# A change to a kernel

A Trainium2 kernel in raw Bass. Each change is traced through the code before it is run; then its result is given, and at the end why.

## The inputs

From the reference program:

~~~python
kernel_name = 'mk_adaln_d1_jaxref_r8_70c74a'
_drawn_inputs = setup_inputs
def setup_inputs(seed: int=0):
    np.random.seed(seed)
    _w = jnp.asarray
    def _L0_attn_setup():
        import math
        import jax, jax.numpy as jnp
        import numpy as np
        HEADS = 16
        key = jax.random.key(seed)
        k1, k2, k3, k4, k5 = jax.random.split(key, 5)
        B, S, D = (2, 256, 128)
        return {'x': jax.random.normal(k1, (B, S, D), dtype=jnp.float32), 'Wqkv': jax.random.normal(k2, (3 * D, D), dtype=jnp.float32) * (1.0 / math.sqrt(D)), 'bqkv': jax.random.normal(k3, (3 * D,), dtype=jnp.float32) * 0.02, 'Wo': jax.random.normal(k4, (D, D), dtype=jnp.float32) * (1.0 / math.sqrt(D)), 'bo': jax.random.normal(k5, (D,), dtype=jnp.float32) * 0.02}
    _L0_attn_in = _L0_attn_setup()
    def _L0_ffn_setup():
        import jax, jax.numpy as jnp
        import numpy as np
        K_TOP = 2
        key = jax.random.key(seed)
        k1, k2, k3 = jax.random.split(key, 3)
        B, S, H, E = (4, 256, 128, 8)
        hidden_states = jax.random.normal(k1, (B, S, H), dtype=jnp.float32)
        router_w = jax.random.normal(k2, (E, H), dtype=jnp.float32) * 0.02
        expert_weights = jax.random.normal(k3, (E, H, H), dtype=jnp.float32) * 0.02
        return {'hidden_states': hidden_states, 'router_w': router_w, 'expert_weights': expert_weights}
    _L0_ffn_in = _L0_ffn_setup()
    _L0_c = _w((lambda *s: np.random.randn(*s).astype(np.float32) * 0.05)(4, 128))
    _L0_wmod = _w((lambda *s: np.random.randn(*s).astype(np.float32) * 0.05)(128, 6 * 128) * 128 ** (-0.5))
    _d = {'L0_attn_x': _L0_attn_in['x'], 'L0_attn_Wqkv': _L0_attn_in['Wqkv'], 'L0_attn_bqkv': _L0_attn_in['bqkv'], 'L0_attn_Wo': _L0_attn_in['Wo'], 'L0_attn_bo': _L0_attn_in['bo'], 'L0_ffn_router_w': _L0_ffn_in['router_w'], 'L0_ffn_expert_weights': _L0_ffn_in['expert_weights'], 'L0_c': _L0_c, 'L0_wmod': _L0_wmod}
    _x0 = _d['L0_attn_x']
    _d['L0_attn_x'] = jax.random.normal(jax.random.fold_in(jax.random.key(seed), 1), (4, 1024, 128), dtype=_x0.dtype)
    del _x0
    return _d
def setup_inputs(seed=0):
    import zlib
    import numpy as np
    out = dict(_drawn_inputs(seed))
    spreads = {}
    factors = {'L0_attn_bqkv': 26.499, 'L0_attn_bo': 8.0}
    for name, (base, spread) in spreads.items():
        noise = np.random.default_rng([zlib.crc32(name.encode()), seed]).standard_normal(out[name].shape)
        drawn = base * np.exp(spread * noise) if base else spread * noise
        out[name] = jnp.asarray(drawn.astype(out[name].dtype))
    for name, factor in factors.items():
        out[name] = (out[name] * factor).astype(out[name].dtype)
    return out
~~~

## The kernel

This version passes the check below. Parts that the changes do not touch are left out, as marked.

~~~python
from contextlib import ExitStack
import concourse.bass as bass
from concourse import mybir
ALU = mybir.AluOpType
ACT = mybir.ActivationFunctionType
AX = mybir.AxisListType
F32 = mybir.dt.float32
F32R = mybir.dt.float32r
U32 = mybir.dt.uint32
I32 = mybir.dt.int32
P = 128
HEADS = 16
# ... lines 13 to 19 left out
def reached(eng, sem, count):
    if not isinstance(count, int) or count > 0:
        eng.wait_ge(sem, count)
# ... lines 23 to 27 left out
def spread(ap, axis, n):
    ap = ap.unsqueeze(axis)
    shape = list(ap.shape)
    shape[axis] = n
    return ap.broadcast_to(shape)
def adaln_block(nc, x, Wqkv, bqkv, Wo, bo, router_w, expert_w, c, wmod, out):
    B, S, D = x.shape
    hd = D // HEADS
    J = HEADS
    R = S // HEADS
    G = P // R
    T = B * S // P
    TB = S // P
    NE = router_w.shape[0]
    TOK = R * J
    KT = TOK // P
    HALF = TOK // 2
    JH = J // 2
# ... lines 46 to 48 left out
    PIECES = ((0, 2), (2, 4), (4, 6), (6, 8))
# ... lines 50 to 55 left out
    with ExitStack() as ctx:
        def sb(name, shape, dt=F32):
            return ctx.enter_context(nc.sbuf_tensor(name, shape, dt))
        def sem(name):
            return ctx.enter_context(nc.semaphore(name))
        x_all = sb("x_all", [P, T, D])
        out_all = sb("out_all", [P, T, D])
        ident = sb("ident", [P, P])
# ... lines 64 to 118 left out
        attn = sb("attn", [P, 8, R])
# ... lines 120 to 122 left out
        valsT = sb("valsT", [P, P])
# ... lines 124 to 126 left out
        moments2 = sb("moments2", [P, 2])
        var_eps2 = sb("var_eps2", [P, 1])
        rstd2 = sb("rstd2", [P, 1])
# ... lines 130 to 143 left out
        pair_w = sb("pair_w", [P, 2])
        pair_pw = sb("pair_pw", [P, 2])
        bias_w = sb("bias_w", [P, 1])
        coef0 = sb("coef0", [P, NE])
        coef1 = sb("coef1", [P, NE])
        coef = sb("coef", [P, NE])
        weighted = sb("weighted", [P, 2, NE, D])
# ... lines 151 to 159 stand in the diff
        ps_side = ctx.enter_context(nc.psum_tensor("ps_side", [P, 512], F32))
        x_first, x_early, x_rest, c_loaded, wmod_loaded, w_loaded, bqkv_loaded, small_loaded, experts_loaded = (
# ... lines 162 to 168 stand in the diff
        dve_consts = sem("dve_consts")
        setup_dve, setup_pe, setup_act, bv_ready = sem("setup_dve"), sem("setup_pe"), sem("setup_act"), sem("bv_ready")
        experts_are_gated = sem("experts_are_gated")
        names = """
            stats1_done moments1_done var1_done rstd1_done xhat_done xhatT_done hT_done qk_ps_done v_ps_done
            qkT_done qk_hi_done qk_parts_done values_done
            squares_done norms_done norm_max_done normT_done norm_top_done bounded_done
            attn_saved sums_inv_done valsT_done attn_proj_done x_gated_done x1_done
            stats2_done moments2_done var2_done rstd2_done x1hat_done x1hatT_done h2T_done logits_done
# ... lines 178 to 184 stand in the diff
        probs_ready = [[sem(f"probs_ready_{k}_{g}") for g in range(G)] for k in range(KT)]
        pv_done = [sem(f"pv_done_{k}") for k in range(KT)]
        experts_done = [sem(f"experts_done_{n}") for n in range(4)]
        weighted_done = [sem(f"weighted_done_{n}") for n in range(4)]
        M_PE, M_DVE = G * KT + 1, G * KT + 3 + 2 * G
        m_scores, m_taken = sem("m_scores"), sem("m_taken")
        def tiles(eng, tile):
# ... lines 192 to 199 left out
        def slot(k, g):
            return 2 if g == 0 else k % 2
        def plus(eng, t, n):
            return t + n if isinstance(t, int) else eng.snap(t + n)
        def times(eng, t, n):
            return t * n if isinstance(t, int) else eng.to_reg(t * n)
        def batch_of(eng, t):
# ... lines 207 to 215 stand in the diff
            reached(eng, q_loaded, loaded_before)
            for h in range(2):
                rows = qk_parts[h * R:(h + 1) * R, 0].bitcast(F32).rearrange("p a (g r) -> p a g r", g=G)
                for place, a in enumerate((0, 1, 0)):
                    if 3 * h + place not in copies:
                        continue
                    eng.dma_start(q_scr[h, :, place].rearrange("g p r -> p g r"), rows[:, a]).then_inc(q_written, 16)
        def read_q(eng, n1, parity, stacks=range(4)):
            q_count, scores_before = times(eng, n1, 96), times(eng, plus(eng, n1, -2), 1)
            reached(eng, scores_ready[KT - 1][G - 1], scores_before)
            reached(eng, q_written, q_count)
            for g in range(G):
# ... lines 228 to 234 left out
        def store(eng, y1, y):
# ... lines 236 to 238 left out
            if isinstance(y, int):
                eng.dma_start(dst, src).then_inc(out_stored, 16)
            else:
                eng.dma_start(dst.rearrange("t p d -> p t d"), src).then_inc(out_stored, 16)
        def write_attn(eng, w1, rows):
            loaded_before = times(eng, plus(eng, w1, -1), 32)
            reached(eng, ev["attn_saved"], w1)
            reached(eng, a_loaded, loaded_before)
            for n in rows:
                g, h, q = n // 2, n % 2, 32 * n
                eng.dma_start(a_scr[8 * h:8 * h + 8, :, g, :].rearrange("j m r -> m j r"), attn[q:q + hd + 1]).then_inc(a_written, 16)
        block = ctx.enter_context(nc.Block())
        @block.sync
        def _(sp):
            sp.dma_start(c_in[:], c).then_inc(c_loaded, 16)
            sp.dma_start(wmod_in[:, 0:2 * D], wmod[:, 0:2 * D]).then_inc(wmod_loaded, 16)
            sp.dma_start(x_all[:, 0:1, :], x_tiles[:, 0:1, :]).then_inc(x_first, 16)
            sp.dma_start(wqkv_in[:], Wqkv.rearrange("(k p) i -> p k i", p=P)).then_inc(w_loaded, 16)
            bias_parts = bqkv.rearrange("(h i c d o) -> c h d i o", h=2, c=3, d=hd, o=1)
            for h in range(2):
                sp.dma_start(bqk_cols[h * R:(h + 1) * R, 0:1], bias_parts[0, h], allow_slow_non_contiguous=True).then_inc(bias_cols_loaded, 16)
            sp.dma_start(bqk_cols[:, 1:2], bqkv.rearrange("(j c d o) -> c d j o", c=3, d=hd, o=1)[1],
                         allow_slow_non_contiguous=True).then_inc(bias_cols_loaded, 16)
            sp.dma_start(bqkv_rows[:], bqkv.partition_broadcast(P)).then_inc(bqkv_loaded, 16)
            sp.dma_start(x_all[:, 1:4, :], x_tiles[:, 1:4, :]).then_inc(x_early, 16)
            sp.dma_start(wmod_in[:, 2 * D:6 * D], wmod[:, 2 * D:6 * D]).then_inc(wmod_loaded, 16)
            sp.dma_start(wo_in[:], Wo).then_inc(small_loaded, 16)
            sp.dma_start(router_in[:], router_w).then_inc(small_loaded, 16)
            sp.dma_start(bo_rows[:], bo.partition_broadcast(P)).then_inc(small_loaded, 16)
            def write_k(n1):
# ... lines 269 to 272 left out
                for g in range(G):
                    sp.dma_start(k_scr[g].rearrange("a p r -> p a r"), src[:, :, g * R:(g + 1) * R]).then_inc(k_written, 16)
            def read_k(n1, parity):
# ... lines 276 to 278 left out
                for g in range(G):
                    rows = k_scr[g].rearrange("a (d j) r -> (a d) (j r)", d=hd)
                    for h in range(2):
                        p0 = 64 * g + 32 * h
                        sp.dma_start(key_stack[p0:p0 + 32, parity].bitcast(F32).rearrange("p j r -> p (j r)"),
                                     spread(rows, 1, 2)).then_inc(k_loaded, 16)
            def prologue():
# ... lines 286 to 289 left out
                sp.dma_start(experts_in[:], expert_w.rearrange("e h o -> h e o")).then_inc(experts_loaded, 16)
# ... lines 291 to 293 left out
            def read_attn(w1):
                vals_before = times(sp, plus(sp, w1, -1), 1)
                written = times(sp, w1, 64)
                reached(sp, a_written, written)
                reached(sp, ev["valsT_done"], vals_before)
                rows = a_scr.rearrange("j m g r -> j m (g r)")
                sp.dma_start(sums[:], rows[:, hd:hd + 1].broadcast_to([J, hd, P])).then_inc(a_loaded, 16)
                sp.dma_start(attnT[:], rows[:, 0:hd]).then_inc(a_loaded, 16)
            def tile(t, parity, before, after):
                if before:
                    read_attn(t)
                if after >= 2:
                    n1 = plus(sp, t, 3)
                    write_k(n1)
                    write_q(sp, n1)
                    read_k(n1, parity)
                    read_q(sp, n1, parity)
# ... lines 311 to 318 stand in the diff
        @block.gpsimd
        def _(pool):
            g = nc.gpsimd
            g.memset(ident[:], 0.0).then_inc(ident0, 1)
            pool.wait_ge(ident0, 1)
            g.affine_select(out=ident[:], in_=ident[:], compare_op=ALU.not_equal, fill=1.0, base=0,
                            pattern=[[-1, P]], channel_multiplier=1).then_inc(ident_ready, 1)
            for e in range(NE):
# ... lines 327 to 330 left out
            def rstd(u1, stats, var_eps, out_, done_in, done_var, done_out):
                reached_apart(pool, ev[done_in], u1, x_rest, 16)
                g.tensor_scalar(var_eps[:], stats[:, 1:2], EPS, 1.0, ALU.add, ALU.mult).then_inc(ev[done_var], 1)
                reached(pool, ev[done_var], u1)
                g.tensor_tensor(out_[:], var_eps[:], minus_half[:], ALU.pow).then_inc(ev[done_out], 1)
            def squares_of_tile(u1):
                reached(pool, ev["qkT_done"], u1)
                flat, src = squares[:].rearrange("p c t -> p (c t)"), qkT[:].rearrange("p c t -> p (c t)")
                g.tensor_tensor(flat, src, src, ALU.mult).then_inc(ev["squares_done"], 1)
# ... lines 340 to 344 left out
            def gated_x(y, y1):
# ... lines 346 to 352 left out
                g.tensor_tensor(dst, src, bias, ALU.add).then_inc(ev["x_gated_done"], 1)
            def router_tail(y1):
                reached_apart(pool, ev["pair_w_done"], y1, x_rest, 16)
                g.tensor_scalar(coef0[:], expert_ids[:], top_idf[:, 0:1], pair_w[:, 0:1], ALU.is_equal, ALU.mult)\
                    .then_inc(ev["coef0_done"], 1)
                g.tensor_scalar(coef1[:], expert_ids[:], top_idf[:, 1:2], pair_w[:, 1:2], ALU.is_equal, ALU.mult)\
                    .then_inc(ev["coef1_done"], 1)
            def router_coef(y1):
# ... lines 361 to 364 left out
                g.tensor_tensor(coef[:], coef0[:], coef1[:], ALU.add).then_inc(ev["coef_done"], 1)
            def mix_eight(y1, ring):
                reached(pool, weighted_done[2], y1)
                reached(pool, weighted_done[3], y1)
                g.tensor_tensor(mix4[:], weighted[:, ring, 0:4, :], weighted[:, ring, 4:8, :], ALU.add).then_inc(ev["mix4_done"], 1)
                reached(pool, ev["mix4_done"], y1)
                g.tensor_tensor(mix2[:], mix4[:, 0:2, :], mix4[:, 2:4, :], ALU.add).then_inc(ev["mix2_done"], 1)
            def mix_two(y, y1, ring):
                reached(pool, ev["mix2_done"], y1)
                g.tensor_tensor(mixed[:], mix2[:, 0, :], mix2[:, 1, :], ALU.add).then_inc(ev["mixed_done"], 1)
                reached(pool, ev["mixed_done"], y1)
                reached(pool, ev["base_done"], y1)
                if isinstance(y, int):
                    g.tensor_tensor(out_all[:, y, :], base[:, ring, :], mixed[:], ALU.add).then_inc(ev["out_done"], 1)
                else:
                    g.tensor_tensor(out_all[:, bass.ds(y, 1), :], base[:, ring:ring + 1, :],
                                    mixed[:].rearrange("p (a d) -> p a d", a=1), ALU.add).then_inc(ev["out_done"], 1)
            def tile(t, parity, before, after, past=0):
# ... lines 383 to 395 left out
                if past < 4 <= before:
                    mix_two(plus(pool, t, -4), plus(pool, t, -3), parity)
# ... lines 398 to 401 left out
            rstd(1, moments1, var_eps1, rstd1, "moments1_done", "var1_done", "rstd1_done")
            squares_of_tile(1)
            for n1 in (2, 3):
                rstd(n1, moments1, var_eps1, rstd1, "moments1_done", "var1_done", "rstd1_done")
            squares_of_tile(2)
            tiles(pool, body)
            router_tail(T - 2)
# ... lines 409 to 423 stand in the diff
            nc.scalar.activation(c_exp[:], cT[:], ACT.Exp, scale=-1.0).then_inc(setup_act, 1)
            def router(y1):
                reached(act, ev["logits0_done"], y1)
                nc.scalar.activation(router_exp[:], logits0[:], ACT.Exp).then_inc(ev["router_exp_done"], 1)
            def tile(t, parity, before, after):
                t1 = plus(act, t, 1)
                for k in range(KT):
                    for g in range(G):
                        reached(act, scores_ready[k][g], t1)
                        reached(act, pv_done[(k - RING) % KT], t if k < RING else t1)
                        nc.scalar.activation(probs[:, k % RING, g, :], ps_scores[:, slot(k, g), :], ACT.Exp, scale=SCALE)\
                            .then_inc(probs_ready[k][g], 1)
                        if before and 5 <= k * G + g < 9:
                            write_attn(act, t, (k * G + g - 5,))
                        if after == 0 and k == KT - 1 and g == 0:
                            router(t - 1)
                    if k == 0 and before >= 3:
                        router(plus(act, t, -2))
                    if k == 3 and before == 0:
                        read_q(act, 2, 1)
                if before == 4:
                    store(act, plus(act, t, -3), plus(act, t, -4))
# ... lines 446 to 479 stand in the diff
        @block.tensor
        def _(pe):
            def keep_warm(n, dst=ps_scores[:, 0, 0:P]):
                for _ in range(n):
                    nc.tensor.matmul(dst, ident[:], ident[:], start=True, stop=True)
            def modulation(chunk):
                return nc.tensor.matmul(ps_attn[:, chunk * B:(chunk + 1) * B], wmod_in[:, chunk * D:(chunk + 1) * D],
                                        siluT[:], start=True, stop=True)
            def setup_first():
                pe.wait_ge(ident_ready, 1)
                keep_warm(2)
                pe.wait_ge(c_loaded, 16)
                nc.tensor.transpose(ps_attn[:, 0:B], c_in[:], ident[0:B, 0:B]).then_inc(setup_pe, 1)
                keep_warm(2)
                pe.wait_ge(w_loaded, 16)
                for k in range(3):
                    mm = nc.tensor.transpose(ps_scores[:, 2, k * P:(k + 1) * P], wqkv_in[:, k, :], ident[:])
                mm.then_inc(setup_pe, 1)
# ... lines 498 to 502 left out
            def setup_columns():
# ... lines 504 to 509 left out
                nc.tensor.transpose(ps_attn[:, 2 * P:3 * P], wo_in[:], ident[:]).then_inc(setup_pe, 1)
            def setup_gates(k):
                pe.wait_ge(setup_dve, SETUP_COLUMNS)
                for b in range(B):
                    mm = nc.tensor.matmul(ps_side[:, b * D:(b + 1) * D], gate_cols[:, k * B + b:k * B + b + 1].broadcast_to([P, P]),
                                          ident[:], start=True, stop=True)
                mm.then_inc(setup_pe, 1)
            def a_transpose(z1):
                reached(pe, ev["xhat_done"], z1)
                nc.tensor.transpose(ps_side[:, 0:P], xhat[:], ident[:]).then_inc(ev["xhatT_done"], 1)
            def a_project_qk(n1, ring):
                reached(pe, ev["hT_done"], n1)
                for c in range(2):
                    mm = nc.tensor.matmul(ps_side[:, c * P:(c + 1) * P], wqkT[:, c, :], hT[:, ring, :], start=True, stop=True)
                mm.then_inc(ev["qk_ps_done"], 1)
            def a_project_v(u1, ring, col):
                for n in range(G):
                    for odd in range(2):
                        mm = nc.tensor.matmul(ps_side[odd * R:(odd + 1) * R, col + n * R:col + (n + 1) * R],
                                              hT[:, ring, n * R:(n + 1) * R], wvT[:, odd].rearrange("p k d -> p (k d)"),
                                              start=True, stop=True)
                mm.then_inc(ev["v_ps_done"], 1)
            def a_norms(ps, n1):
                reached(pe, ev["squares_done"], n1)
                for n in range(2):
                    mm = nc.tensor.matmul(ps[:, n * J:(n + 1) * J], squares[:, n, :], head_sum[:, n, :], start=True, stop=True)
                mm.then_inc(ev["norms_done"], 1)
            def a_normT(ps, u1):
                reached(pe, ev["norm_max_done"], u1)
                nc.tensor.matmul(ps, norm_max[:].broadcast_to([P, P]), ident_r[:], start=True, stop=True).then_inc(ev["normT_done"], 1)
            def exact_maxima(t, parity):
# ... lines 541 to 543 left out
                for n in range(G * KT):
# ... lines 545 to 548 left out
                    for hh in range(2):
                        mm = nc.tensor.matmul(ps_scores[:, n % 2, hh * HALF:(hh + 1) * HALF],
# ... lines 551 to 553 left out
                    mm.then_inc(m_scores, 1)
                reached(pe, m_taken, taken0 + (1 + G * KT + 3))
                for g in range(G):
                    for k in range(KT):
                        p0 = 64 * g + 32 * (k // 4)
                        mm = nc.tensor.matmul(ps_scores[p0:p0 + 2, g, (k % 4) * P:(k % 4 + 1) * P],
                                              max_parts[:, g * KT + k, :], ident[:], start=True, stop=True,
                                              tile_position=(0, p0))
                mm.then_inc(m_scores, 1)
                reached(pe, m_taken, taken0 + (1 + M_DVE))
            def scores(t, t1, parity, k, exact):
# ... lines 565 to 568 left out
                for g in range(G):
                    for h in range(2):
                        p0 = 64 * g + 32 * h
                        out_ = ps_scores[:, slot(k, g), h * HALF:(h + 1) * HALF]
                        mm = nc.tensor.matmul(out_, key_stack[p0:p0 + 32, parity, 2 * k:2 * k + 2, :].rearrange("p j r -> p (j r)"),
                                              query_stack[p0:p0 + 32, parity, :, :].rearrange("p i r -> p (i r)"),
                                              start=True, stop=not exact, tile_position=(p0, 0))
                        if exact:
                            mm = nc.tensor.matmul(out_, ones[p0:p0 + 2, :], max_rows[p0:p0 + 2, :],
                                                  start=False, stop=True, tile_position=(p0, 0))
                    if exact or h == 1:
                        mm.then_inc(scores_ready[k][g], 1)
            def weigh(t, t1, parity, k):
                if k == 0:
                    reached(pe, ev["attn_saved"], t)
                    reached(pe, ev["values_done"], t1)
                for g in range(G):
                    reached(pe, probs_ready[k][g], t1)
                    for h in range(2):
                        q = 32 * (2 * g + h)
                        mm = nc.tensor.matmul(ps_attn[q:q + 32, :], values[:, parity, g, k, :],
                                              probs[:, k % RING, g, h * HALF:(h + 1) * HALF],
                                              start=(k == 0), stop=(k == KT - 1), tile_position=(0, q))
                mm.then_inc(pv_done[k], 1)
            def c_project(ps, y1, b):
                reached_apart(pe, ev["valsT_done"], y1, setup_dve, SETUP_ALL)
                rhs = wo_gated[:, b, :] if isinstance(b, int) else wo_gated[:, bass.ds(b, 1), :].rearrange("p a d -> p (a d)")
                nc.tensor.matmul(ps[:, 0:P], valsT[:], rhs, start=True, stop=True).then_inc(ev["attn_proj_done"], 1)
            def c_transpose(ps, y1):
                reached(pe, ev["x1hat_done"], y1)
                nc.tensor.transpose(ps[:, 0:P], x1hat[:], ident[:]).then_inc(ev["x1hatT_done"], 1)
            def c_logits(ps, y1, ring):
                reached(pe, ev["h2T_done"], y1)
                nc.tensor.matmul(ps[:, P:P + NE], h2T[:, ring, :], routerT[:], start=True, stop=True)\
                    .then_inc(ev["logits_done"], 1)
            def c_experts(ps, y, b, ring, piece):
                e0, e1 = PIECES[piece]
                if piece == 0:
                    pe.wait_ge(experts_are_gated, min(y + 1, B) if isinstance(y, int) else B)
                if isinstance(b, int):
                    rhs = experts_gated[:, b, e0:e1, :].rearrange("p e d -> p (e d)")
                else:
                    rhs = experts_gated[:, bass.ds(b, 1), e0:e1, :].rearrange("p a e d -> p (a e d)")
                nc.tensor.matmul(ps[:, 4 * P - (e1 - e0) * D:4 * P], h2T[:, ring, :], rhs, start=True, stop=True)\
                    .then_inc(experts_done[piece], 1)
# ... lines 614 to 687 left out
            def tile(t, parity, before, after):
# ... lines 689 to 701 left out
                for k in range(0, KT, 2):
# ... lines 703 to 710 left out
                    if k == 4:
# ... lines 712 to 714 left out
                        side2(ps_side, at, batch, parity, before, after, 0)
                    if k == 6:
                        drained2(at, before, after, 0)
                        side3(ps_side, at, batch, parity, before, after, 0)
                    with pe.If(flag == 0):
                        between_sides(at, parity, before, k + 1, True)
                    with pe.Else():
                        between_sides(at, parity, before, k + 1, False)
            def finish():
# ... lines 724 to 763 stand in the diff
            a_project_qk(1, 0)
            a_project_v(1, 0, 2 * P)
            setup_columns()
            reached(pe, ev["qkT_done"], 1)
            reached(pe, ev["values_done"], 1)
            pe.wait_ge(dve_consts, 2)
            a_norms(ps_scores[:, 1, 0:2 * J], 1)
            a_normT(ps_scores[:, 1, HALF:HALF + P], 1)
# ... lines 772 to 779 left out
        def _(dve):
# ... lines 781 to 794 left out
            def a_xhat(z, z1):
# ... lines 796 to 799 left out
                v.tensor_scalar(dst, src, moments1[:, 0:1], rstd1[:], ALU.subtract, ALU.mult).then_inc(ev["xhat_done"], 1)
# ... lines 801 to 807 left out
            def a_qk(n1):
                reached(dve, ev["qk_ps_done"], n1)
                v.tensor_tensor(qkT[:], ps_side[:, 0:2 * P].rearrange("p (c t) -> p c t", c=2), spread(bqk_cols[:], 2, P),
                                ALU.add).then_inc(ev["qkT_done"], 1)
# ... lines 812 to 825 left out
            def a_norm_max(ps, n1):
                reached(dve, ev["norms_done"], n1)
                v.tensor_reduce(norm_max[:], ps, AX.X, ALU.max).then_inc(ev["norm_max_done"], 1)
# ... lines 829 to 834 left out
            def exact_maxima(t, t1, parity):
                reached_apart(dve, ev["bounded_done"], t1, x_first, 16)
                is_bounded = dve.value_load(bounded_int[0:1, parity, :], min_val=0, max_val=1)
                with dve.If(is_bounded == 0):
                    scores0, taken0 = plus(dve, t, 0) * M_PE, plus(dve, t, 0) * M_DVE
                    for n in range(G * KT):
                        reached(dve, m_scores, scores0 + (n + 1))
                        v.tensor_reduce(row_max[:, n:n + 1], ps_scores[:, n % 2, :], AX.X, ALU.max).then_inc(m_taken, 1)
                    reached(dve, m_taken, taken0 + (1 + G * KT))
                    v.tensor_scalar(max_neg[:], row_max[:], -1.0, None, ALU.mult)
                    v.tensor_scalar(max_hi[:], row_max[:], -1.0, None, ALU.mult).then_inc(m_taken, 1)
# ... lines 846 to 849 left out
                    for g in range(G):
                        for h in range(2):
                            rows = slice(64 * g + 32 * h, 64 * g + 32 * h + 2)
                            v.tensor_copy(max_rows[rows, :], ps_scores[rows, g, 0:HALF]).then_inc(m_taken, 1)
                with dve.Else():
                    dve.sem_inc(m_taken, M_DVE)
            def c_save(y1):
# ... lines 857 to 859 left out
                v.tensor_copy(attn[:].rearrange("p j r -> p (j r)"), ps_attn[:]).then_inc(ev["attn_saved"], 1)
            def c_vals(y1):
                loaded = times(dve, y1, 32)
                reached(dve, a_loaded, loaded)
                v.reciprocal(sums_inv[:], sums[:]).then_inc(ev["sums_inv_done"], 1)
                reached(dve, ev["sums_inv_done"], y1)
                v.tensor_tensor(valsT[:], attnT[:], sums_inv[:], ALU.mult).then_inc(ev["valsT_done"], 1)
            def c_x1(ps, y1, ring):
                reached(dve, ev["attn_proj_done"], y1)
                reached(dve, ev["x_gated_done"], y1)
                v.tensor_tensor(x1[:, ring, :], ps[:, 0:P], x_gated[:], ALU.add).then_inc(ev["x1_done"], 1)
                reached(dve, ev["x1_done"], y1)
                v.bn_stats(stats2[:], x1[:, ring, :]).then_inc(ev["stats2_done"], 1)
                reached_apart(dve, ev["stats2_done"], y1, x_rest, 16)
                v.bn_aggr(moments2[:], stats2[:]).then_inc(ev["moments2_done"], 1)
            def c_x1hat(y1, ring):
                reached(dve, ev["rstd2_done"], y1)
                reached(dve, ev["moments2_done"], y1)
                v.tensor_scalar(x1hat[:], x1[:, ring, :], moments2[:, 0:1], rstd2[:], ALU.subtract, ALU.mult)\
                    .then_inc(ev["x1hat_done"], 1)
            def c_h2T(ps, y, y1, ring):
                experts_before = plus(dve, y1, -2)
                reached(dve, ev["x1hatT_done"], y1)
                reached(dve, experts_done[3], experts_before)
                v.tensor_scalar(h2T[:, ring, :], ps[:, 0:P], mod_col(y, 3), mod_col(y, 2), ALU.mult, ALU.add)\
                    .then_inc(ev["h2T_done"], 1)
            def c_logits(ps, y1):
                logits = ps[:, P:P + NE]
                reached_apart(dve, ev["logits_done"], y1, x_rest, 16)
                v.max(top_logits[:], logits).then_inc(ev["top_logits_done"], 1)
                reached(dve, ev["top_logits_done"], y1)
                v.tensor_scalar(logits0[:], logits, top_logits[:, 0:1], None, ALU.subtract).then_inc(ev["logits0_done"], 1)
            def c_router_top(y1):
# ... lines 893 to 908 left out
                v.tensor_scalar(pair_eps[:], pair_sum[:], TOP_EPS, None, ALU.add).then_inc(ev["pair_eps_done"], 1)
            def c_router_weights(y1):
                reached(dve, ev["pair_eps_done"], y1)
                v.reciprocal(pair_inv[:], pair_eps[:]).then_inc(ev["pair_inv_done"], 1)
                reached(dve, ev["pair_inv_done"], y1)
                reached(dve, ev["top_idf_done"], y1)
                v.tensor_scalar(pair_w[:], top_p[:, 0:2], pair_inv[:], None, ALU.mult).then_inc(ev["pair_w_done"], 1)
            def c_router_base(y, y1, ring):
                reached(dve, ev["pair_w_done"], y1)
                v.tensor_tensor(pair_pw[:], top_p[:, 0:2], pair_w[:], ALU.mult).then_inc(ev["pair_pw_done"], 1)
                reached(dve, ev["pair_pw_done"], y1)
                v.tensor_tensor(bias_w[:], pair_pw[:, 0:1], pair_pw[:, 1:2], ALU.add).then_inc(ev["bias_w_done"], 1)
# ... lines 921 to 925 left out
                v.scalar_tensor_tensor(out=base[:, ring, :], in0=gate, scalar=bias_w[:], in1=x1[:, ring, :], op0=ALU.mult,
                                       op1=ALU.add).then_inc(ev["base_done"], 1)
            def c_weigh(ps, y1, ring, piece):
                e0, e1 = PIECES[piece]
                mix_before = plus(dve, y1, -2)
                reached(dve, experts_done[piece], y1)
                if piece == 0:
                    reached(dve, ev["coef_done"], y1)
                    reached(dve, ev["mix4_done"], mix_before)
                v.tensor_tensor(weighted[:, ring, e0:e1, :],
                                ps[:, 4 * P - (e1 - e0) * D:4 * P].rearrange("p (e d) -> p e d", d=D),
                                spread(coef[:, e0:e1], 2, D), ALU.mult).then_inc(weighted_done[piece], 1)
# ... lines 938 to 969 left out
            def tile(banks, t, parity, before, after, past):
# ... lines 971 to 1015 left out
                if after >= 0 and before:
                    c_vals(t)
                written3(at, before, after, past)
                if after >= 2:
                    a_norm_max(banks[3][:, P + NE:P + NE + 2 * J], at[3])
                if after >= 3:
                    a_hT(at[3], at[4], 1 - parity)
                if past < 2 <= before:
                    c_logits(banks[3], at[-1])
                if past < 3 <= before:
                    c_weigh(banks[3], at[-2], 1 - parity, 1)
                if after == 0:
# ... lines 1028 to 1079 stand in the diff
                return v.tensor_scalar(dst, src, float(k % 2), None, ALU.add)
            def prologue():
                a_hT(0, 1, 0)
                dve.wait_ge(bias_cols_loaded, 16 * 3)
                reached(dve, ev["v_ps_done"], 1)
                a_qk(1)
                a_qk_parts(0, 1)
# ... lines 1087 to 1089 left out
                a_norm_max(ps_scores[:, 1, 0:2 * J], 1)
# ... lines 1091 to 1102 left out
            def head_sums():
# ... lines 1104 to 1106 left out
                v.tensor_reduce(head_rows[:, 1], ident[:].rearrange("p (d j) -> p j d", d=hd), AX.X, ALU.add).then_inc(dve_consts, 1)
# ... lines 1108 to 1180 left out
~~~

## The check

Each version is built for the chip and then run in the instruction-level simulator with its race detector on. The run must end, and the outputs must be finite and agree with the reference within bounds. A version can fail by a data race, a semaphore race, a deadlock, NaN or inf, wrong values, a read of memory that it has not written, or a refusal by the build. The simulator fills memory that was never written with NaN and refuses most reads of bytes that still belong to an earlier tile.

## Change 1, to the kernel above

~~~diff
--- before.py
+++ after.py
@@ -151,9 +151,9 @@
         mix4 = sb("mix4", [P, 4, D])
         mix2 = sb("mix2", [P, 2, D])
         mixed = sb("mixed", [P, D])
-        tail_pairs = sb("tail_pairs", [P, 2, 2, D])
-        tail_four = sb("tail_four", [P, 2, D])
-        tail_sum = sb("tail_sum", [P, D])
+        coef_last = sb("coef_last", [P, NE])
+        last_inv = sb("last_inv", [R, 2 * G, JH])
+        last_rows = sb("last_rows", [R, 2 * G, JH, hd])
         base = sb("base", [P, 2, D])
         ps_scores = ctx.enter_context(nc.psum_tensor("ps_scores", [P, SLOTS, TOK], F32))
         ps_attn = ctx.enter_context(nc.psum_tensor("ps_attn", [P, 512], F32))
@@ -162,7 +162,7 @@
             sem("x_first"), sem("x_early"), sem("x_rest"), sem("c_loaded"), sem("wmod_loaded"), sem("w_loaded"), sem("bqkv_loaded"),
             sem("small_loaded"), sem("experts_loaded"))
         bias_cols_loaded = sem("bias_cols_loaded")
-        out_stored, out_last = sem("out_stored"), sem("out_last")
+        out_stored = sem("out_stored")
         k_written, q_written, k_loaded, q_loaded = sem("k_written"), sem("q_written"), sem("k_loaded"), sem("q_loaded")
         a_written, a_loaded = sem("a_written"), sem("a_loaded")
         ident0, ident_ready, pool_consts = sem("ident0"), sem("ident_ready"), sem("pool_consts")
@@ -178,7 +178,7 @@
             top_logits_done logits0_done router_exp_done router_sum_done router_inv_done router_p_done top_p_done top_id_done
             top_idf_done pair_sum_done pair_eps_done pair_inv_done pair_w_done pair_pw_done bias_w_done
             coef0_done coef1_done coef_done
-            tail_mix_done base_done mix4_done mix2_done mixed_done out_done
+            attn_half_saved last_rowsT_done last_inv_done last_rows_done last_valsT_done experts_summed base_done mix4_done mix2_done mixed_done out_done
         """.split()
         ev = {n: sem(n) for n in names}
         scores_ready = [[sem(f"scores_ready_{k}_{g}") for g in range(G)] for k in range(KT)]
@@ -207,9 +207,14 @@
             return t // TB if isinstance(t, int) else eng.snap(t // TB, min_val=0, max_val=B - 1)
         def tail_bank(n):
             return ps_scores[:, n // 2, (n % 2) * HALF:(n % 2 + 1) * HALF]
-        TAIL_BANKS = {(T - 4, 2): 0, (T - 4, 3): 1, (T - 3, 0): 2, (T - 3, 1): 3, (T - 3, 2): 4, (T - 3, 3): 5,
-                      (T - 2, 0): 0, (T - 2, 1): 1, (T - 2, 2): 2, (T - 2, 3): 3,
-                      (T - 1, 0): 4, (T - 1, 1): 5, (T - 1, 2): 0, (T - 1, 3): 1}
+        TAIL_BANKS = {(T - 4, 2): 0, (T - 4, 3): 1, (T - 3, 0): 2, (T - 3, 1): 3, (T - 3, 2): 0, (T - 3, 3): 1,
+                      (T - 2, 0): 2, (T - 2, 1): 3, (T - 2, 2): 0, (T - 2, 3): 1, (T - 1, 1): 2, (T - 1, 2): 3, (T - 1, 3): 0}
+        LAST_ROWS = ps_scores[0:R, 2, :].rearrange("r (i n m) -> r n i m", i=JH, n=2 * G)
+        def tail_piece(y, piece):
+            return ps_side if (y, piece) == (T - 1, 0) else tail_bank(TAIL_BANKS[y, piece])
+        def tail_sum(y):
+            place = (y - (T - 4)) // 2
+            return tail_bank(4 + y % 2)[:, place * D:(place + 1) * D]
         def write_q(eng, n1, copies=range(6)):
             loaded_before = times(eng, plus(eng, n1, -1), 64)
             reached(eng, ev["qk_parts_done"], n1)
@@ -311,8 +316,6 @@
             prologue()
             sp.dma_start(x_all[:, 4:T, :], x_tiles[:, 4:T, :]).then_inc(x_rest, 16)
             tiles(sp, tile)
-            write_attn(sp, T, (2, 3))
-            read_attn(T)
             for y in range(T - 4, T - 1):
                 store(sp, y + 1, y)
             sp.wait_ge(out_stored, 16 * T)
@@ -409,15 +412,9 @@
             rstd(T - 1, moments2, var_eps2, rstd2, "moments2_done", "var2_done", "rstd2_done")
             router_coef(T - 2)
             gated_x(T - 1, T)
-            mix_eight(T - 3, 0)
-            mix_two(T - 4, T - 3, 0)
+            rstd(T, moments2, var_eps2, rstd2, "moments2_done", "var2_done", "rstd2_done")
             router_tail(T - 1)
             router_coef(T - 1)
-            rstd(T, moments2, var_eps2, rstd2, "moments2_done", "var2_done", "rstd2_done")
-            mix_eight(T - 2, 1)
-            mix_two(T - 3, T - 2, 1)
-            mix_eight(T - 1, 0)
-            mix_two(T - 2, T - 1, 0)
         @block.scalar
         def _(act):
             act.wait_ge(setup_dve, SETUP_CT)
@@ -446,34 +443,38 @@
             write_q(act, 1, (0, 1, 2, 3))
             read_q(act, 1, 0, (0, 1, 2))
             def weigh(y, piece):
-                y1, ring, ps, (e0, e1) = y + 1, y % 2, tail_bank(TAIL_BANKS[y, piece]), PIECES[piece]
+                y1, ring, ps, (e0, e1) = y + 1, y % 2, tail_piece(y, piece), PIECES[piece]
+                factors = coef_last if y == T - 1 else coef
                 reached(act, experts_done[piece], y1)
                 reached(act, ev["coef_done"], y1)
-                reached(act, ev["mix4_done"], y1 - 2)
+                if y < T - 2:
+                    reached(act, ev["mix4_done"], y1 - 2)
+                else:
+                    reached(act, ev["experts_summed"], y - (T - 3))
                 for e in range(e0, e1):
                     ins = nc.scalar.activation(weighted[:, ring, e, :], ps[:, 4 * P - (e1 - e) * D:4 * P - (e1 - e - 1) * D], ACT.Copy,
-                                               scale=coef[:, e:e + 1])
+                                               scale=factors[:, e:e + 1])
                 ins.then_inc(weighted_done[piece], 1)
             def save():
                 reached(act, pv_done[KT - 1], T)
                 reached(act, a_written, 64 * (T - 1))
-                nc.scalar.activation(attn[:].rearrange("p j r -> p (j r)"), ps_attn[:], ACT.Copy).then_inc(ev["attn_saved"], 1)
+                nc.scalar.activation(attn[:, 0:4].rearrange("p j r -> p (j r)"), ps_attn[:, 0:4 * R], ACT.Copy)\
+                    .then_inc(ev["attn_half_saved"], 1)
             def store_last():
-                reached(act, out_last, 1)
+                reached(act, ev["out_done"], T)
                 act.dma_start(out_tiles[T - 1], out_all[:, T - 1, :]).then_inc(out_stored, 16)
             tiles(act, tile)
             save()
-            write_attn(act, T, (0, 1))
             weigh(T - 4, 2)
             weigh(T - 4, 3)
             weigh(T - 3, 0)
             weigh(T - 3, 1)
             weigh(T - 3, 2)
+            weigh(T - 3, 3)
             router(T - 1)
-            weigh(T - 3, 3)
+            router(T)
             for piece in range(4):
                 weigh(T - 2, piece)
-            router(T)
             weigh(T - 1, 2)
             weigh(T - 1, 3)
             store_last()
@@ -724,40 +725,61 @@
                 for k in (KT - 2, KT - 1):
                     weigh(T - 1, T, 1, k)
                 def experts(y, piece):
-                    c_experts(tail_bank(TAIL_BANKS[y, piece]), y, y // TB, y % 2, piece)
+                    c_experts(tail_piece(y, piece), y, y // TB, y % 2, piece)
+                def sum_experts(y):
+                    for piece in range(4):
+                        reached(pe, weighted_done[piece], y + 1)
+                    for e in range(NE):
+                        mm = nc.tensor.matmul(tail_sum(y), ident[:], weighted[:, y % 2, e, :], start=(e == 0), stop=(e == NE - 1))
+                    mm.then_inc(ev["experts_summed"], 1)
                 reached(pe, weighted_done[1], T - 3)
                 c_project(ps_side, T - 1, (T - 2) // TB)
                 experts(T - 4, 2)
                 experts(T - 4, 3)
+                reached(pe, ev["attn_half_saved"], 1)
+                for i in range(JH):
+                    if i == 4:
+                        reached(pe, ev["attn_saved"], T)
+                    mm = nc.tensor.transpose(ps_scores[0:R, 2, i * P:(i + 1) * P], attn[:, i, :], ident[:])
+                mm.then_inc(ev["last_rowsT_done"], 1)
                 experts(T - 3, 0)
                 experts(T - 3, 1)
+                reached(pe, ev["last_rows_done"], 1)
+                for g in range(G):
+                    mm = nc.tensor.transpose(ps_attn[:, 3 * P + g * R:3 * P + (g + 1) * R],
+                                             last_rows[:, 2 * g:2 * g + 2].rearrange("r h i d -> r (h i d)"), ident[0:R, 0:R])
+                mm.then_inc(ev["last_valsT_done"], 1)
                 c_transpose(ps_side[:, P:2 * P], T - 1)
-                experts(T - 3, 2)
-                experts(T - 3, 3)
+                c_project(ps_attn, T, (T - 1) // TB)
                 c_logits(ps_side[:, P:3 * P], T - 1, 0)
                 reached(pe, weighted_done[2], T - 3)
+                experts(T - 3, 2)
+                reached(pe, weighted_done[3], T - 3)
+                experts(T - 3, 3)
+                sum_experts(T - 4)
+                reached(pe, weighted_done[0], T - 2)
                 experts(T - 2, 0)
-                reached(pe, weighted_done[3], T - 3)
+                keep_warm(2, tail_bank(5)[:, 2 * P:3 * P])
+                c_transpose(ps_attn[:, P:2 * P], T)
+                reached(pe, weighted_done[1], T - 2)
                 experts(T - 2, 1)
-                reached(pe, weighted_done[0], T - 2)
-                experts(T - 2, 2)
-                reached(pe, weighted_done[1], T - 2)
-                experts(T - 2, 3)
-                reached(pe, weighted_done[3], T - 2)
-                keep_warm(4, tail_bank(5)[:, 0:P])
-                reached(pe, ev["attn_saved"], T)
-                c_project(ps_attn, T, (T - 1) // TB)
-                keep_warm(5, tail_bank(5)[:, 0:P])
-                c_transpose(ps_attn[:, P:2 * P], T)
                 c_logits(ps_attn[:, P:3 * P], T, 1)
                 reached(pe, weighted_done[2], T - 2)
+                experts(T - 2, 2)
+                reached(pe, weighted_done[3], T - 2)
+                experts(T - 2, 3)
+                sum_experts(T - 3)
                 experts(T - 1, 0)
-                reached(pe, weighted_done[3], T - 2)
+                reached(pe, weighted_done[0], T - 1)
                 experts(T - 1, 1)
-                reached(pe, weighted_done[0], T - 1)
+                reached(pe, weighted_done[1], T - 1)
                 experts(T - 1, 2)
-                reached(pe, weighted_done[1], T - 1)
+                reached(pe, weighted_done[2], T - 1)
                 experts(T - 1, 3)
+                reached(pe, ev["out_done"], T - 3)
+                sum_experts(T - 2)
+                reached(pe, ev["out_done"], T - 2)
+                sum_experts(T - 1)
             setup_first()
             a_transpose(1)
             pe.wait_ge(setup_dve, SETUP_WQKV)
@@ -1028,52 +1050,66 @@
                     c_router_top(t - 1)
                     c_router_weights(t - 1)
                     c_router_base(t - 2, t - 1, parity)
-            def c_coef(y1):
-                reached(dve, weighted_done[3], y1 - 1)
-                reached(dve, ev["pair_w_done"], y1)
+            def save_half():
+                reached(dve, pv_done[KT - 1], T)
+                reached(dve, a_written, 64 * (T - 1))
+                v.tensor_copy(attn[:, 4:8].rearrange("p j r -> p (j r)"), ps_attn[:, 4 * R:8 * R]).then_inc(ev["attn_saved"], 1)
+            def last_values():
+                reached(dve, ev["last_rowsT_done"], 1)
+                v.reciprocal(last_inv[:], LAST_ROWS[:, :, :, hd]).then_inc(ev["last_inv_done"], 1)
+                reached(dve, ev["last_inv_done"], 1)
+                v.tensor_tensor(last_rows[:], LAST_ROWS[:, :, :, 0:hd], spread(last_inv[:], 3, hd), ALU.mult)\
+                    .then_inc(ev["last_rows_done"], 1)
+            def last_valsT():
+                reached(dve, ev["last_valsT_done"], 1)
+                v.tensor_copy(valsT[:], ps_attn[:, 3 * P:4 * P]).then_inc(ev["valsT_done"], 1)
+            def last_coef():
+                reached(dve, ev["coef_done"], T - 1)
+                reached(dve, ev["pair_w_done"], T)
                 v.tensor_scalar(coef0[:], expert_ids[:], top_idf[:, 0:1], pair_w[:, 0:1], ALU.is_equal, ALU.mult)\
                     .then_inc(ev["coef0_done"], 1)
                 v.tensor_scalar(coef1[:], expert_ids[:], top_idf[:, 1:2], pair_w[:, 1:2], ALU.is_equal, ALU.mult)\
                     .then_inc(ev["coef1_done"], 1)
-                reached(dve, ev["coef0_done"], y1)
-                reached(dve, ev["coef1_done"], y1)
-                v.tensor_tensor(coef[:], coef0[:], coef1[:], ALU.add).then_inc(ev["coef_done"], 1)
-            def mix_last():
-                reached(dve, weighted_done[0], T)
-                reached(dve, weighted_done[1], T)
-                v.tensor_tensor(tail_pairs[:, 0], weighted[:, 1, 0:2, :], weighted[:, 1, 2:4, :], ALU.add)\
-                    .then_inc(ev["tail_mix_done"], 1)
-                reached(dve, weighted_done[2], T)
-                reached(dve, weighted_done[3], T)
-                v.tensor_tensor(tail_pairs[:, 1], weighted[:, 1, 4:6, :], weighted[:, 1, 6:8, :], ALU.add)\
-                    .then_inc(ev["tail_mix_done"], 1)
-                reached(dve, ev["tail_mix_done"], 2)
-                v.tensor_tensor(tail_four[:], tail_pairs[:, 0], tail_pairs[:, 1], ALU.add).then_inc(ev["tail_mix_done"], 1)
-                reached(dve, ev["tail_mix_done"], 3)
-                v.tensor_tensor(tail_sum[:], tail_four[:, 0, :], tail_four[:, 1, :], ALU.add).then_inc(ev["tail_mix_done"], 1)
-                reached(dve, ev["tail_mix_done"], 4)
-                reached(dve, ev["base_done"], T)
-                v.tensor_tensor(out_all[:, T - 1, :], base[:, 1, :], tail_sum[:], ALU.add).then_inc(out_last, 1)
+                reached(dve, ev["coef0_done"], T)
+                reached(dve, ev["coef1_done"], T)
+                v.tensor_tensor(coef_last[:], coef0[:], coef1[:], ALU.add).then_inc(ev["coef_done"], 1)
+            def last_weigh(piece):
+                e0, e1 = PIECES[piece]
+                reached(dve, experts_done[piece], T)
+                reached(dve, ev["coef_done"], T)
+                reached(dve, ev["experts_summed"], 2)
+                v.tensor_tensor(weighted[:, 1, e0:e1, :], tail_piece(T - 1, piece)[:, 2 * P:4 * P].rearrange("p (e d) -> p e d", d=D),
+                                spread(coef_last[:, e0:e1], 2, D), ALU.mult).then_inc(weighted_done[piece], 1)
+            def add_experts(y):
+                reached(dve, ev["out_done"], y)
+                reached(dve, ev["experts_summed"], y - (T - 5))
+                reached(dve, ev["base_done"], y + 1)
+                v.tensor_tensor(out_all[:, y, :], base[:, y % 2, :], tail_sum(y), ALU.add).then_inc(ev["out_done"], 1)
             def last():
+                save_half()
                 c_x1(ps_side, T - 1, 0)
+                last_values()
                 c_x1hat(T - 1, 0)
+                last_valsT()
                 c_h2T(ps_side[:, P:2 * P], T - 2, T - 1, 0)
+                c_x1(ps_attn, T, 1)
                 c_logits(ps_side[:, P:3 * P], T - 1)
+                c_x1hat(T, 1)
                 c_router_top(T - 1)
-                c_vals(T)
+                c_h2T(ps_attn[:, P:2 * P], T - 1, T, 1)
                 c_router_weights(T - 1)
-                c_x1(ps_attn, T, 1)
+                c_logits(ps_attn[:, P:3 * P], T)
+                add_experts(T - 4)
                 c_router_base(T - 2, T - 1, 0)
-                c_x1hat(T, 1)
-                c_h2T(ps_attn[:, P:2 * P], T - 1, T, 1)
-                c_logits(ps_attn[:, P:3 * P], T)
                 c_router_top(T)
                 c_router_weights(T)
-                c_coef(T)
+                last_coef()
+                add_experts(T - 3)
                 for piece in range(2):
-                    c_weigh(tail_bank(TAIL_BANKS[T - 1, piece]), T, 1, piece)
+                    last_weigh(piece)
                 c_router_base(T - 1, T, 1)
-                mix_last()
+                add_experts(T - 2)
+                add_experts(T - 1)
             def save_modulation(k, chunk):
                 dst = mod_tab[:].rearrange("p (b i) k -> p b i k", i=TB)[:, :, :, k]
                 src = spread(ps_attn[:, chunk * B:(chunk + 1) * B], 2, TB)
~~~

### Trace

1. The diff, in order.
 - SBUF: the `tail_*` buffers go; `coef_last`, `last_inv` [64,4,8] and `last_rows` [64,4,8,8] come.
 - Semaphores: `out_last` and `tail_mix_done` go; `attn_half_saved`, `last_rowsT_done`, `last_inv_done`, `last_rows_done`, `last_valsT_done`, `experts_summed` come.
 - `TAIL_BANKS` now uses banks 0-3; `tail_piece` puts (T-1,0) in `ps_side`; `tail_sum` uses banks 4 and 5; `LAST_ROWS` views slot 2.
 - SP: the last DRAM round trip of attn goes.
 - Pool: the last mixes go, `rstd(T)` moves up.
 - ACT: saves half of `ps_attn`, new order of `weigh` and `router`, `coef_last` for T-1.
 - PE: transposes for the last tile and `sum_experts`.
 - DVE: `save_half`, `last_values`, `last_valsT`, `last_coef`, `last_weigh`, `add_experts`.

2. Sizes. S=1024, so R=64, G=2, T=32, KT=8, TOK=1024, HALF=512. Slot 2 is banks 4 and 5. The new SBUF buffers take 32+128+1024 bytes per partition and the removed ones 2048+1024+512, so space shrinks.

3. Layout of the last tile. Is valsT the same as through DRAM? `attn[:, i, :]` is [128,64]; its transpose is 64 rows by 128 columns at i*128, columns n*32+m with n=2g+h. `LAST_ROWS` is r,n,i,m and m=hd holds the sum. `last_rows[:, 2*g:2*g+2]` flattens to (h i d)=128 columns, head 8h+i, and transposes to [128,64] at column 3P+g*64. The DRAM path put (j m) on partitions and (g r) on columns. These agree. The operands are 64 partitions with `ident[0:R, 0:R]`, output 128x64 in one bank.

4. Attn hand-off. ACT reads ps_attn columns 0-255 and DVE columns 256-511, both after `pv_done[KT - 1]`. PE waits for `attn_half_saved` 1 and, at i=4, `attn_saved` T before it transposes those parts. PE writes ps_attn again only after `last_rows_done`. Data dependencies hold. However, both reads can overlap in one bank and the same quadrants; the Trainium skill's PSUM page says ScalarE-read with VectorE-read in one bank and quadrant raises a collision. Whether the checker's detector counts two reads is not shown. This stays a possible fault.

5. Expert banks. (T-3,2) takes bank 0 after `weighted_done[2]` T-3; (T-3,3) bank 1 after `[3]` T-3; (T-2,0) bank 2 after `[0]` T-2; (T-2,1) bank 3 after `[1]` T-2; (T-2,2) and (T-2,3) banks 0 and 1 after `[2]`, `[3]` T-2; (T-1,1) bank 2 after `[0]` T-1; (T-1,2) bank 3 after `[1]` T-1; (T-1,3) bank 0 after `[2]` T-1. By counts each names the reader of that bank. `ps_side` for (T-1,0): DVE's logits read precedes `h2T_done` T, which PE has met.

6. Sum banks. T-4 and T-2 share bank 4, T-3 and T-1 bank 5. PE waits `out_done` T-3 before sum T-2 and T-2 before sum T-1, so no PE write meets a DVE read. `keep_warm` on bank 5 falls after `last_rows_done` and before sum T-3. Closed.

7. `out_done`. The Pool loop ends with `mix_two(T-5, T-4)`, count T-4. `add_experts(T-4)` waits for T-4 and raises to T-3; the others chain to T. The incrementer changes engine, but the wait orders it.

8. Single buffers. `rstd2` and `moments2` are rewritten after x1hat(T-1). `router_exp` for T waits on logits0 T, issued on DVE after `c_router_top(T - 1)`. `coef0` and `coef1` on DVE follow `coef_done` T-1 from Pool. `base` ring 0 is rewritten after `add_experts(T - 4)`, ring 1 after `add_experts(T - 3)`. Closed on the printed lines.

9. Deadlock. PE reaches c_logits(T) needing x1hat T, hence rstd T, moments2 T, c_x1(T), valsT T: all upstream. `add_experts(T-4)` needs sum T-4, which needs ACT `weigh(T-3, 3)` at no point and, of DVE's work, only the earlier through h2T(T-1). ACT `router(T)` needs DVE c_logits(T), placed before `add_experts(T-4)`. No cycle.

10. `weighted_done[0]`. Who raises it to T-1 and to T? ACT `weigh(T - 2, 0)` is meant for T-1, DVE `last_weigh(0)` for T. Is the DVE increment after the ACT one? `last_weigh(0)` waits on three things:
 - `experts_done[0]` T: PE `experts(T - 1, 0)`. Before it PE waits `weighted_done` only up to T-2 (inside `sum_experts(T - 3)`), which are the weighs of T-3.
 - `coef_done` T: DVE's own, after Pool's T-1. The removed `c_coef` had `reached(dve, weighted_done[3], y1 - 1)`, that is T-1, which put DVE after all four ACT weighs of T-2. `last_coef` has no such wait.
 - `experts_summed` 2: sums T-4 and T-3 only.
 DVE also needs `router_exp_done` T through the router, but ACT issues that router before `for piece in range(4): weigh(T - 2, piece)`. Nothing printed orders ACT's weigh(T-2,0) before DVE's increment.

11. Consequence. PE executes `reached(pe, weighted_done[0], T - 1)` before `experts(T - 1, 1)` into bank 2. The count stands at T-2=30; either ACT's or DVE's increment makes it 31. If DVE's comes first, PE overwrites bank 2 while ACT has not read (T-2,0). So the wait can be met by different increments.

12. The same for piece 1: DVE `last_weigh(1)` needs experts_done[1] T, for which PE waited only on `weighted_done[0]` T-1. ACT `weigh(T - 2, 1)` is not in that chain, yet PE waits `weighted_done[1]` T-1. Pieces 2 and 3 are raised by ACT alone and stay ordered. Left-out router and coefficient waits are unseen, but the printed path gives no order.

13. Weighing. Layout, banks, sums and progress come out right. The removed wait on ACT's T-2 weighs leaves two engines incrementing `weighted_done[0]` and `[1]` unordered before a PE wait, on every schedule as an ordering matter. The overlapping reads in step 4 come earlier but need a detector that counts reads against reads. The forecast is a semaphore race.

Verdict before the run: it fails with a semaphore race (chance of passing: 27 in 100).

### Result

The version failed with a data race.

~~~text
PsumBankConflict: PSUM bank conflict (core 0): DVE READ(ps_attn) and the earlier Activation READ(ps_attn) both use PSUM bank 6, partitions 0-31, and nothing orders them: the earlier instruction is Activation instruction #707 and engine DVE is only synchronized with Activation instructions through #705.
Prior Instruction I-1379 : ACT Activation wait:S[a_written]>=1984 out=[dt.float32@attn_set:[[512, 128], [1, 256]]] in=[dt.float32@ps_attn_set:[[512, 128], [1, 256]], 0, 1, 0] func=ActivationFunctionType.Copy  update:S[attn_half_saved]++1
Current Instruction I-6749 : DVE TensorCopy wait:S[a_written]>=1984 out=[dt.float32@attn_set+256:[[512, 128], [1, 256]]] in=[dt.float32@ps_attn_set+256:[[512, 128], [1, 256]]]  update:S[attn_saved]++1
~~~

## Trying a fix

Step 4 found it: Activation #707 (I-1379) is `save()`, DVE I-6749 is `save_half`; both read `ps_attn`, bank 6. DVE must await `attn_half_saved`; one wait keeps both halves. The `weighted_done` race of steps 10 to 12 gets its missing T-1 wait in `last_weigh`.

~~~diff
--- before.py
+++ after.py
@@ -1053,4 +1053,5 @@
             def save_half():
                 reached(dve, pv_done[KT - 1], T)
+                reached(dve, ev["attn_half_saved"], 1)
                 reached(dve, a_written, 64 * (T - 1))
                 v.tensor_copy(attn[:, 4:8].rearrange("p j r -> p (j r)"), ps_attn[:, 4 * R:8 * R]).then_inc(ev["attn_saved"], 1)
@@ -1076,4 +1077,5 @@
             def last_weigh(piece):
                 e0, e1 = PIECES[piece]
+                reached(dve, weighted_done[piece], T - 1)
                 reached(dve, experts_done[piece], T)
                 reached(dve, ev["coef_done"], T)
~~~

The DVE read now starts after the Activation read has completed, and each DVE increment to T follows Activation's to T-1. Neither wait closes a cycle: `save()` needs nothing from `last()`, and `weigh(T - 2, piece)` needs only logits and sums produced before `last_weigh`. No buffer or count changes. The main remaining risk is a left-out wait in the router or coefficient helpers that the new order upsets; the printed chains favour a pass. Chance of passing: 82 in 100.

The patched version passed the check.

The run confirms that with both waits the check passes; no run tested either wait alone, so the pass does not show that the `last_weigh` wait was needed, and the patched version was not run on a chip. The `save_half` wait cures the conflict and gives up only the overlap of the two reads. The forecast's "needs only logits and sums" is too narrow: `weigh(T - 2, piece)` also waits for `experts_done[piece]` and for `coef_done` at T-1, both also met before `last_weigh` needs it.

## Why change 1 failed

The Trainium skill's PSUM page decides it: two engines may not access one bank and quadrant together, read against read included, and disjoint columns do not help. Before the change one ACT instruction read all of `ps_attn`.

A chip would likely be harmed (not run): both reads are released by the same waits, and the skill measured such overlaps raising `PSUM_COLLISION`, with readers mostly getting wrong data.

The trace in hindsight. Step 4 left the pair "a possible fault" because it doubted that the detector counts two reads, and step 13 ranked it below the semaphore race on that doubt. Yet the two waits of `save_half()` repeat those of `save()`, so nothing ordered the reads on any schedule. Both also come before the tail's `last_weigh` work.

The semaphore fault of steps 10 to 12 stands on the printed lines, but no run showed it. A DVE increment of `weighted_done[0]` or `[1]` could meet PE's wait for T-1 in place of ACT's. In the patched version DVE waits for T-1 first, so its increment is ordered after those that PE's wait counts.

Step 5 took the counts for pieces 0 and 1 of T-2 as naming the bank's reader; steps 11 and 12 correct that, yet step 13 still says that the banks come out right.

To carry over. When a change splits one engine's read of a PSUM bank between ScalarE and VectorE, check that a wait orders the two reads where they share a quadrant, even if their columns are disjoint. Shared preconditions release both and order neither.
